# A change to a kernel

A Trainium2 kernel in raw Bass. Each change is traced through the code before it is run; then its result is given, and at the end why.

## The inputs

The reference program's inputs, by name, type and shape:

~~~text
x: float32 [2, 512, 512]
ctx_2048: float32 [2, 1024, 512]
mask_BxS2_bk0: bool [2, 1024]
mask_BxS2_ff1: float32 [2, 1024]
L0_attn_Wq: float32 [512, 512]
L0_attn_Wk: float32 [512, 512]
L0_attn_Wv: float32 [512, 512]
L0_attn_Wo: float32 [512, 512]
L0_ffn_gate_weight: float32 [16, 512]
L0_ffn_e_score_correction_bias: float32 [16]
L0_ffn_gate_proj: float32 [16, 352, 512]
L0_ffn_up_proj: float32 [16, 352, 512]
L0_ffn_down_proj: float32 [16, 512, 352]
L0_ffn_shared_gate_w: float32 [704, 512]
L0_ffn_shared_up_w: float32 [704, 512]
L0_ffn_shared_down_w: float32 [512, 704]
L1_attn_w_in: float32 [3072, 512]
L1_attn_w_out: float32 [512, 2048]
L1_attn_rms_w: float32 [512]
L1_xattn_Wq: float32 [512, 512]
L1_xattn_bq: float32 [512]
L1_xattn_Wk: float32 [512, 512]
L1_xattn_bk: float32 [512]
L1_xattn_Wv: float32 [512, 512]
L1_xattn_bv: float32 [512]
L1_xattn_Wqf: float32 [64, 32]
L1_xattn_Wkf: float32 [64, 32]
L1_xattn_Wo: float32 [512, 512]
L1_xattn_bo: float32 [512]
L1_ffn_w_shared1: float32 [512, 352]
L1_ffn_w_shared2: float32 [352, 512]
L1_ffn_w1: float32 [8, 512, 352]
L1_ffn_w2: float32 [8, 352, 512]
L1_ffn_w_router: float32 [512, 8]
~~~

## The kernel

This version passes the check below. Parts that the changes do not touch are left out, as marked.

~~~python
from contextlib import ExitStack
import concourse.bass as bass
from concourse import mybir
F32 = mybir.dt.float32
F32R = mybir.dt.float32r
BF16 = mybir.dt.bfloat16
I32 = mybir.dt.int32
U8 = mybir.dt.uint8
ALU = mybir.AluOpType
ACT = mybir.ActivationFunctionType
AX = mybir.AxisListType
P = 128
B, T, D = 2, 512, 512
NTOK = B * T
NT = NTOK // P
TT = T // P
# ... lines 17 to 25 left out
class Signal:
    def __init__(self, sem):
        self.sem, self.value, self.by, self.planned, self.raised = sem, {}, {}, 0, {}
    def plan(self, key, by=1):
        assert key not in self.value, key
        self.planned += by
        self.value[key], self.by[key] = self.planned, by
    def after(self, *key):
        return self.sem, self.value[key]
    def up(self, *key):
        step = 16 if self.by[key] >= 16 else 1
        self.raised[key] = self.raised.get(key, 0) + step
        assert self.raised[key] <= self.by[key], key
        return self.sem, step
class Chain:
    def __init__(self, sem):
        self.sem, self.n = sem, 0
    def up(self):
        self.n += 1
        return self.sem, 1
    def now(self):
        return self.sem, self.n
class Kernel:
# ... lines 49 to 55 left out
    def event(self, name, stage=""):
# ... lines 57 to 60 left out
    def constants(self, t):
        e = self.pool
        self.ones, self.earlier = self.sb("ones", [P], BF16), self.sb("earlier", [P], BF16)
        self.upto, self.full, self.number = self.sb("upto", [16, 16]), self.sb("full", [7]), self.sb("number", [64])
# ... lines 65 to 72 left out
        e.memset(self.upto[:, :, :], 1.0).then_inc(*s_ones.up())
# ... lines 74 to 85 left out
        self.pool_registers = [self.pool.alloc_register(f"expert{i}") for i in range(5)]
# ... lines 87 to 102 left out
    def sb(self, name, shape, dt=F32, scope=None):
        return (scope or self.ctx).enter_context(self.nc.sbuf_tensor(name, [P] + list(shape), dt))
def product(pe, out, lhs, rhs, first=True, last=True, check=True):
# ... lines 106 to 118 left out
class Norm:
    def __init__(self, k, name, sb, y=None, rms=None, banks=None):
# ... lines 121 to 128 left out
        self.s_shift, self.s_x, self.s_w = k.event("shift", "n"), k.event("moved", "n"), k.event("rms", "n")
# ... lines 130 to 140 left out
    def _inverse_root(self):
# ... lines 142 to 145 left out
        e.tensor_scalar(i.bitcast(I32), i.bitcast(I32), -1.0, float(0x5F3759DF), ALU.mult, ALU.add).then_inc(*d.up())
# ... lines 147 to 188 left out
    def dve_shift(self):
# ... lines 190 to 195 left out
        e.sem_inc(*self.s_shift.up(self.name))
# ... lines 197 to 277 left out
    def pool_tile(self, i):
# ... lines 279 to 283 left out
        if i == NT - 1:
            m.then_inc(*self.s_x.up(self.name))
class Attention:
    SLOTS, SR, TR, OB = 3, 4, 3, 7
# ... lines 288 to 298 left out
        sb = lambda nm, shape, dt=F32: k.sb(f"{name}_{nm}", shape, dt, s)
# ... lines 300 to 311 left out
        self.PH, self.PL = [PHL[:, i, :] for i in range(2)], [PHL[:, 2 + i, :] for i in range(2)]
        self.top, self.total, self.inv = (sb(x, [self.SLOTS, 4]) for x in ("top", "total", "inv"))
# ... lines 314 to 358 left out
    def split(self, m):
# ... lines 360 to 365 left out
        if n in self.SPLIT:
            c, ahead = self.SPLIT[n]
            if j + ahead < self.STEPS:
                of.append((j + ahead, c))
        return of
    def plan(self):
        k, N = self.k, self.name
        sig = lambda x: k.event(x, "a")
        self.s_w = [sig("w0"), sig("w1")]
        self.s_cs = sig("cs")
        self.s_turn = [sig("turn0"), sig("turn1")]
        self.s_stack = [[sig(f"stack{s}{part}") for part in range(2)] for s in range(2)]
        self.s_proj, self.s_vt, self.s_s, self.s_tp, self.s_av, self.s_out = map(sig, (
            "proj", "vt", "s", "tp", "av", "out"))
        self.s_whi, self.s_hi, self.s_vev, self.s_vhi, self.s_ex, self.s_phi, self.s_ohi, self.s_rhi = map(
            sig, ("whi", "hi", "vev", "vhi", "ex", "phi", "ohi", "rhi"))
        self.s_lo, self.s_vlo, self.s_mx, self.s_inv, self.s_plo, self.s_x, self.s_olo, self.s_p1, self.s_p3 = map(
            sig, ("lo", "vlo", "mx", "inv", "plo", "x", "olo", "p1", "p3"))
        self.s_zero, self.s_wlo, self.s_p2, self.s_nrm = map(sig, ("zero", "wlo", "p2", "nrm"))
# ... lines 385 to 402 left out
        for m in self.loops:
# ... lines 404 to 406 left out
            for x in self.fill(m):
# ... lines 408 to 438 left out
                else:
                    self.s_out.plan((N,) + x[1:])
                    self.s_x.plan((N,) + x[1:])
# ... lines 442 to 462 left out
        up, dn = slice(0, hd), slice(hd, P)
# ... lines 464 to 471 left out
        e, N = self.k.sp, self.name
# ... lines 473 to 517 left out
    def pool(self, entry):
        e, N = self.k.pool, self.name
# ... lines 520 to 528 left out
        last = self.causal[:, T - P:T]
        e.wait_ge(*self.k.g.now())
        e.affine_select(out=last, in_=last, compare_op=ALU.is_ge, fill=MASKED, base=0, pattern=[[-1, P]],
# ... lines 532 to 557 left out
        e, N = self.k.pool, self.name
# ... lines 559 to 561 left out
    def act(self, entry):
        e, N = self.k.act, self.name
# ... lines 564 to 566 left out
        for m in self.loops:
# ... lines 568 to 575 left out
            if 0 <= m < self.M:
                sl = m % self.SLOTS
                for ci, chunk in enumerate(self.CHUNKS):
                    e.wait_ge(*self.s_mx.after(N, m, chunk[-1][0]))
                    for i, off in chunk:
                        E = self.E[sl][:, self.E_AT[i]:self.E_AT[i] + P * (i + 1)]
                        x = e.activation(E, E, ACT.Exp, scale=-1.0, bias=self.top[:, sl, i:i + 1],
# ... lines 583 to 597 left out
            if 3 <= m < self.M + 3 and self.jobs[m - 3][3] == self.heads - 1:
                j, b, r, h = self.jobs[m - 3]
                e.wait_ge(*self.s_av.after(N, m - 3))
                e.activation(self.QH[:, r, b * T:b * T + T], self.k.bank[self.OB][:, :], ACT.Copy).then_inc(
                    *self.s_ohi.up(N, j, r, b))
    def _act_rotated(self, m):
        e, N = self.k.act, self.name
# ... lines 605 to 612 left out
    def _act_weights(self, j, c):
        e, N = self.k.act, self.name
        r = self.raw_slot[j, c]
        e.wait_ge(*self.s_w[r].after(N, j, c))
        if j:
            e.wait_ge(*(self.s_out.after(N, j - 1, NT - 1) if c >= self.wt else self.s_proj.after(N, j - 1, c, B - 1)))
        e.activation(self.WH[:, c, :, :], self.raw[:, r, :, :], ACT.Copy).then_inc(*self.s_whi.up(N, j, c))
    def _act_fill(self, m):
        e, N = self.k.act, self.name
# ... lines 622 to 648 left out
    def dve(self, entry, loaded=None):
        e, N, X = self.k.dve, self.name, self.k.X
# ... lines 651 to 660 left out
        for m in self.loops:
            if m == self.M and self.rotary is None:
                e.wait_ge(*self.k.s_cleared.after())
            if 0 <= m < self.M:
                sl = m % self.SLOTS
                for ci, chunk in enumerate(self.CHUNKS):
                    bank = self.k.bank[self.score_bank[m, ci]]
                    e.wait_ge(*self.s_s.after(N, m, ci))
                    for i, off in chunk:
                        w = P * (i + 1)
                        e.tensor_tensor_reduce(self.E[sl][:, self.E_AT[i]:self.E_AT[i] + w], self.causal[:, T - w:T],
                                               bank[:, off:off + w], -1.0, HUGE, ALU.add, ALU.min,
                                               self.top[:, sl, i:i + 1]).then_inc(*self.s_mx.up(N, m, i))
# ... lines 674 to 694 left out
            if 3 <= m < self.M + 3 and self.jobs[m - 3][3] == self.heads - 1:
# ... lines 696 to 698 left out
                low_part(e, self.QL[:, r, a], self.k.bank[self.OB][:, :], self.QH[:, r, a]).then_inc(
                    *self.s_olo.up(N, j, r, b))
    def _dve_rotate(self, x):
        e, N, s = self.k.dve, self.name, self.slot[x]
# ... lines 703 to 708 left out
    def _dve_fill(self, m):
        e, N, X = self.k.dve, self.name, self.k.X
        for x in self.fill(m):
# ... lines 712 to 727 left out
            else:
                _, j, g = x
                e.wait_ge(*self.s_out.after(N, j, g))
                if j:
                    e.wait_ge(*self.s_x.after(N, j - 1, g))
                elif g == 0 and self.norm.rms is not None:
                    e.wait_ge(*self.norm.s_x.after(N))
                e.tensor_tensor(X[:, g, :], bank[:, :], X[:, g, :], ALU.add).then_inc(*self.s_x.up(N, j, g))
                if j == self.STEPS - 1:
                    e.wait_ge(*self.s_x.after(N, j, g))
                    self.k.row_stats(g)
    def pe(self, entry):
        e, N = self.k.pe, self.name
# ... lines 741 to 758 left out
    def _pe_fill(self, m, emptied):
        e, N, Q = self.k.pe, self.name, self.qtiles
        y = lambda kk, a: (self.k.YH[:, kk, a], self.k.YL[:, kk, a])
        for x in self.fill(m):
# ... lines 763 to 785 left out
            else:
# ... lines 787 to 797 left out
                emptied[bk] = self.s_x.after(N, j, g)
    def _pe_scores(self, m, emptied):
        e, N = self.k.pe, self.name
# ... lines 801 to 823 left out
        e, N, sl = self.k.pe, self.name, m % self.SLOTS
# ... lines 825 to 838 left out
    def _pe_values(self, m, emptied):
        e, N = self.k.pe, self.name
# ... lines 841 to 843 left out
        if h == 0 and self.OB in emptied:
            e.wait_ge(*emptied[self.OB])
        for ci, chunk in enumerate(self.TCHUNKS):
            e.wait_ge(*self.s_plo.after(N, m, ci))
            for sblk, _ in chunk:
                a = slice(self.P_AT[sblk], self.P_AT[sblk] + T - sblk * P)
                t = product(e, self.k.bank[self.OB][:, sblk * P:T],
                            [(self.VH[:, h, b * TT + sblk, :], self.VL[:, h, b * TT + sblk, :])],
                            [(self.PH[m % 2][:, a], self.PL[m % 2][:, a])],
                            first=h == 0 and sblk == 0, last=h == self.heads - 1 and ci == 2)
        t.then_inc(*self.s_av.up(N, m))
        if h == self.heads - 1:
            emptied[self.OB] = self.s_olo.after(N, j, r, b)
    def projections_done(self):
        return self.s_proj.after(self.name, *[x[1:] for m in self.loops for x in self.fill(m) if x[0] == "P"][-1])
    def end(self):
        self.scope.close()
        return self.s_x.after(self.name, self.STEPS - 1, NT - 1)
class Memory:
    HALF = CT // 2
    def __init__(self, k, ctxT, ctx_rows, mask):
        self.k, self.ctxT, self.rows, self.mask = k, ctxT, ctx_rows, mask
        self.scale = float(D) ** -0.5
        self.scope = s = ExitStack()
        sb = lambda nm, shape, dt=F32: k.sb(f"m_{nm}", shape, dt, s)
# ... lines 869 to 871 left out
        self.ma, self.mf = sb("ma", [B, SC], U8), sb("mf", [SC])
        self.mb, self.valid, self.ones = sb("mb", [B, SC], BF16), sb("valid", [B]), sb("ones", [P], BF16)
        self.E = [sb(f"E{i}", [SC]) for i in range(2)]
        self.PH, self.PL = [sb(f"PH{i}", [SC], F32R) for i in range(2)], [sb(f"PL{i}", [SC], F32R) for i in range(2)]
        self.top, self.total = sb("top", [NT, 2]), sb("total", [NT, 2])
        self.nb, self.inv = sb("nb", [NT]), sb("inv", [NT])
        self.norm = Norm(k, "m", lambda nm, shape: sb(f"n_{nm}", shape), banks=list(range(NT)))
        sig = lambda x: k.event(x, "m")
        self.s_mask, self.s_c0, self.s_c1, self.s_r = map(sig, ("mask", "c0", "c1", "r"))
        self.s_ones, self.s_mf, self.s_mb, self.s_clo_pool, self.s_rlo_pool = map(
            sig, ("ones", "mf", "mb", "clo_pool", "rlo_pool"))
        self.s_valid, self.s_clo_dve, self.s_rlo_dve = map(sig, ("valid", "clo_dve", "rlo"))
        self.s_chi, self.s_rhi, self.s_phi, self.s_ex = map(sig, ("chi", "rhi", "phi", "ex"))
        self.s_s, self.s_tp, self.s_out = map(sig, ("s", "tp", "out"))
        self.s_nb, self.s_plo, self.s_x = map(sig, ("nb", "plo", "x"))
        self.s_mask.plan((), 32)
        self.s_ones.plan(())
        for b in range(B):
# ... lines 890 to 901 left out
        for i in range(NT):
# ... lines 903 to 906 left out
            for s_ in (self.s_out, self.s_nb, self.s_x):
# ... lines 908 to 910 left out
    def sp(self, entry):
        e = self.k.sp
        e.wait_ge(*entry)
        for b in range(B):
            e.dma_start(self.ma[:, b, :], self.mask[b].rearrange("(a n) -> a n", a=1).broadcast_to([P, SC])).then_inc(
                *self.s_mask.up())
        for b in range(B):
# ... lines 918 to 1033 left out
    def _dve_top(self, n):
        e, d, nb = self.k.dve, self.k.d, self.nb[:, n:n + 1]
        for h in range(2):
            e.wait_ge(*self.s_s.after(n, h))
            e.tensor_reduce(self.top[:, n, h:h + 1], self.k.bank[(2 * n + h) % 4][:, :], AX.X, ALU.max).then_inc(*d.up())
        e.wait_ge(*d.now())
        e.tensor_reduce(nb, self.top[:, n, :], AX.X, ALU.max, negate=True).then_inc(*d.up())
# ... lines 1041 to 1055 left out
    def _dve_add(self, i):
# ... lines 1057 to 1059 left out
        e.scalar_tensor_tensor(out=X[:, i, :], in0=self.k.bank[6 + i % 2][:, :], scalar=self.inv[:, i:i + 1], in1=X[:, i, :],
                               op0=ALU.mult, op1=ALU.add).then_inc(*self.s_x.up(i))
        e.wait_ge(*self.s_x.after(i))
# ... lines 1063 to 1088 left out
    def _pe_out(self, i, emptied):
# ... lines 1090 to 1099 left out
        emptied[bk] = self.s_x.after(i)
# ... lines 1101 to 1111 left out
    def _pe_scores(self, i, emptied):
# ... lines 1113 to 1117 left out
        for h in range(2):
# ... lines 1119 to 1121 left out
            product(e, self.k.bank[bk][:, :], [(self.k.YH[:, kk, ts], self.k.YL[:, kk, ts]) for kk in range(KD)],
                    [(self.CH[:, kk, a], self.CL[:, kk, a]) for kk in range(KD)], last=False)
# ... lines 1124 to 1128 left out
    def end(self):
        self.scope.close()
        return self.s_x.after(NT - 1)
class Mixture:
    XB, OB, UB, DB = 3, 2, 3, 3
    def __init__(self, k, name, w_up, w_down, routed, shared, gated, router, bias, top):
        self.k, self.name, self.w_up, self.w_down = k, name, w_up, w_down
        self.R, self.shared, self.gated, self.router, self.bias, self.top = routed, shared, gated, router, bias, top
        self.NR = (top * NTOK + routed * (P - 1)) // P
        self.scope = s = ExitStack()
        sb = lambda nm, shape, dt=F32: k.sb(f"{name}_{nm}", shape, dt, s)
        self.sb = sb
        R, cols = routed, INNER * (2 if gated else 1)
# ... lines 1142 to 1149 left out
        xb, ob = sb("xb", [self.XB * D]), sb("ob", [self.OB * D])
        self.xb, self.ob = ([x[:, i * D:(i + 1) * D] for i in range(n)] for x, n in ((xb, self.XB), (ob, self.OB)))
        self.scratch, self.taken = {"early": xb, "late": ob}, {"early": 0, "late": 0}
        self.XH, self.XL = sb("XH", [KD, P], F32R), sb("XL", [KD, P], F32R)
        self.gate = sb("gate", [INNER])
        self.HH, self.HL = sb("HH", [3, P], F32R), sb("HL", [3, P], F32R)
        self.rw, self.RH, self.RL = sb("rw", [KD, R]), sb("rh", [KD, R], F32R), sb("rl", [KD, R], F32R)
        self.bs, self.sc, self.den = sb("bs", [R]), sb("sc", [NT, R]), sb("den", [NT])
# ... lines 1158 to 1164 stand in the diff
        self.first, self.last = NT, NT + self.NR - 1
        self.groups = 4 if bias is not None else 1
        self.experts = [0] + [shared + g * (R // self.groups) + x for x in range(R // self.groups)
                              for g in range(self.groups)] + list(range(1, shared))
        self.plan()
    def scratched(self, name, where, shape):
        n = 1
# ... lines 1172 to 1186 left out
    def out_bank(self, n):
        return 6 if n < self.first else 6 + n % 2
# ... lines 1189 to 1192 left out
    def plan(self):
        k, N = self.k, self.name
        sig = lambda x: k.event(x, "f")
        self.s_router, self.s_bias = sig("router"), sig("bias")
        self.s_up, self.s_down = sig("up"), sig("down")
        self.s_xin = [sig(f"x_in{i}") for i in range(self.XB)]
        self.s_kept = [sig(f"kept{i}") for i in range(self.OB)]
        self.s_uhi_act, self.s_dhi_act, self.s_rhi, self.s_prob = map(sig, ("uhi_act", "dhi_act", "rhi", "prob"))
        self.s_xhi, self.s_gate, self.s_hthi = map(sig, ("xhi", "gate", "hthi"))
# ... lines 1202 to 1208 stand in the diff
        self.s_across, self.s_turned = sig("across"), sig("turned")
        self.s_logits, self.s_pos, self.s_xt, self.s_g, self.s_u, self.s_ht, self.s_out = map(
            sig, ("logits", "pos", "xt", "g", "u", "ht", "out"))
        self.s_router.plan((N,), 16)
        if self.bias is not None:
            self.s_bias.plan((N,), 16)
        else:
            self.s_shifted.plan((N,))
        for s_ in (self.s_rhi, self.s_rlo, self.s_logits, self.s_prob, self.s_chosen, self.s_pos, self.s_place,
                   self.s_owner, self.s_ends):
            s_.plan((N,))
        for b in range(B):
# ... lines 1221 to 1224 left out
        for i in range(2):
            self.s_dhi_act.plan((N, i))
        for w in range(len(self.experts)):
            self.s_up.plan((N, w), 16)
            for s_ in (self.s_ulo, self.s_dlo) + ((self.s_uhi, self.s_dhi) if w else ()):
                s_.plan((N, w))
            self.s_down.plan((N, w), 32)
# ... lines 1232 to 1250 stand in the diff
            if kind == "routed":
                self.s_xin[i % self.XB].plan((N, i), 16)
                self.s_kept[i % self.OB].plan((N, i), 16)
                for s_ in (self.s_xt, self.s_xhi, self.s_xlo):
                    s_.plan((N, i))
        for j in range(self.top):
# ... lines 1257 to 1266 stand in the diff
    def buffer(self, w):
        return (self.s_ulo.value[self.name, w]) % self.UB
    def down_buffer(self, w):
        return (self.s_dlo.value[self.name, w]) % self.DB
    def sp(self, entry):
        e, N = self.k.sp, self.name
# ... lines 1273 to 1277 left out
        for n in range(self.first - 2, self.last + 3):
            i = n + 2 - self.first
            if i < self.NR:
                if i < self.top:
                    e.wait_ge(*self.s_sent[i].after(N))
                if i >= self.XB:
                    e.wait_ge(*self.s_xt.after(N, i - self.XB))
                e.dma_start(self.xb[i % self.XB], self.k.table[i * P:i * P + P, :]).then_inc(
                    *self.s_xin[i % self.XB].up(N, i))
            i = n - 2 - self.first
            if i >= 0:
# ... lines 1289 to 1301 stand in the diff
        self._load_up(0)
        self._load_down(0)
        e.wait_ge(*self.norm.s_y.after(N, NT - 1))
        for kk in range(KD):
            e.wait_ge(*self.s_uhi_act.after(N, kk))
            m = low_part(e, self.UL[:, self.buffer(0), kk, :], self.uraw[:, kk, :], self.UH[:, self.buffer(0), kk, :])
        m.then_inc(*self.s_ulo.up(N, 0))
# ... lines 1309 to 1312 left out
        m.then_inc(*self.s_dlo.up(N, 0))
# ... lines 1314 to 1317 left out
        for j in range(self.top):
# ... lines 1319 to 1321 left out
            for i in range(NT):
                e.indirect_dma_start(out=self.k.table[0:self.NR * P, :],
                                     out_offset=bass.IndirectOffsetOnAxis(ap=self.idx[:, j, i:i + 1], axis=0),
                                     in_=self.rows[i], in_offset=None).then_inc(*self.s_sent[j].up(N))
# ... lines 1326 to 1328 left out
        e.wait_ge(*self.s_ends.after(N))
        for w in range(4, W + 1):
            if (w - 4) % 4 == 0:
                n = min(4, W + 1 - w)
                regs = self.k.pool_registers[0:n]
                self._load_bounded(e, self.k.pool_loaded[0:n], regs, self.ends[0:1, w - 4:w - 4 + n])
            e.wait_ge(self.s_out.sem, regs[(w - 4) % 4])
            e.sem_inc(*self.s_passed.up(N, w))
# ... lines 1337 to 1370 stand in the diff
            e.reg_alu(reg, x, 1, ALU.max)
    def _pool_add(self, j, i):
        e, X, row, g = self.k.pool, self.k.X, self.back[j % 2][i], self.k.g
        e.wait_ge(*self.s_got[j % 2][i].after(self.name, j))
        e.tensor_scalar(row, row, self.wj[:, j, i:i + 1], 0.0, ALU.mult, ALU.add).then_inc(*g.up())
        e.wait_ge(*g.now())
        if j:
            e.wait_ge(*self.added[j - 1, i])
        e.tensor_tensor(X[:, i, :], X[:, i, :], row, ALU.add).then_inc(*g.up())
        self.added[j, i] = g.now()
    def _gather(self, j, i):
        self.k.pool.indirect_dma_start(
            out=self.back[j % 2][i], out_offset=None, in_=self.k.table[0:self.NR * P, :],
            in_offset=bass.IndirectOffsetOnAxis(ap=self.idx[:, j, i:i + 1], axis=0)).then_inc(
            *self.s_got[j % 2][i].up(self.name, j))
    def halves(self):
        return (slice(0, P), slice(0, 2)), (slice(0, 96), slice(2, 3))
    def _load_up(self, w):
        e, N = self.k.pool, self.name
        if w:
            e.wait_ge(*self.s_ulo.after(N, w - 1))
        e.dma_start(self.uraw[:, :, :], self.w_up[self.experts[w]]).then_inc(*self.s_up.up(N, w))
# ... lines 1393 to 1395 left out
    def _load_down(self, w):
        e, N, x = self.k.pool, self.name, self.experts[w]
        if w:
            e.wait_ge(*self.s_dlo.after(N, w - 1))
# ... lines 1400 to 1402 left out
    def _up(self, w):
        e, N, b = self.k.pool, self.name, self.buffer(w)
# ... lines 1405 to 1407 left out
        low_part(e, self.UL[:, b, :, :], self.uraw[:, :, :], self.UH[:, b, :, :]).then_inc(*self.s_ulo.up(N, w))
        if w + 1 < len(self.experts):
            self._load_up(w + 1)
    def _down(self, w):
        e, N, b = self.k.pool, self.name, self.down_buffer(w)
# ... lines 1413 to 1419 left out
        m.then_inc(*self.s_dlo.up(N, w))
        if w + 1 < len(self.experts):
            self._load_down(w + 1)
    def act(self, entry):
        e, N, bank = self.k.act, self.name, self.k.bank
# ... lines 1425 to 1435 left out
        for n in range(len(self.steps)):
            if n == self.first:
# ... lines 1438 to 1442 left out
            if self.first <= n < self.last:
                self._act_rows(n + 1 - self.first)
# ... lines 1445 to 1451 left out
        e, N = self.k.act, self.name
        e.wait_ge(*self.s_across.after(N, b))
        e.activation(self.ob[b][0:self.R, :], self.k.bank[4 + b][0:self.R, :], ACT.Copy).then_inc(*self.s_turned.up(N, b))
    def _act_rows(self, i):
        e, N = self.k.act, self.name
        e.wait_ge(*self.s_xt.after(N, i))
        if i >= 1:
            e.wait_ge(*(self.s_u if self.gated else self.s_g).after(N, self.first + i - 1))
# ... lines 1460 to 1462 left out
        e, N, b, db = self.k.act, self.name, self.buffer(0), self.down_buffer(0)
# ... lines 1464 to 1477 left out
    def dve(self, entry):
        e, N, X, bank = self.k.dve, self.name, self.k.X, self.k.bank
# ... lines 1480 to 1485 left out
        adds, done = self.adds, 0
# ... lines 1487 to 1489 left out
        for n in range(len(self.steps) + 1):
            if n == self.first:
                self._evict(n - 1)
                self._dve_rows(0)
            if n < len(self.steps) and self.gated:
# ... lines 1495 to 1500 left out
            if self.first <= n < self.last:
                self._dve_rows(n + 1 - self.first)
            if n >= 1 and n != self.first:
                self._evict(n - 1)
            if n < len(self.steps):
                e.wait_ge(*self.s_hthi.after(N, n))
                for ps, cs, src in self._transposed():
                    m = low_part(e, self.HL[ps, cs, :], src, self.HH[ps, cs, :])
                m.then_inc(*self.s_htlo.up(N, n))
            if n < NT:
                self._some(routing, 200 if n == NT - 1 else 10 if self.gated else 7)
# ... lines 1512 to 1520 stand in the diff
        for _ in range(n):
            next(steps, None)
    def _dve_rows(self, i):
        e, N = self.k.dve, self.name
        e.wait_ge(*self.s_xhi.after(N, i))
        low_part(e, self.XL[:, :, :], self.k.bank[0][:, :].rearrange("p (c t) -> p c t", c=KD),
                 self.XH[:, :, :]).then_inc(*self.s_xlo.up(N, i))
    def _evict(self, n):
        e, N, X = self.k.dve, self.name, self.k.X
        kind, x, i = self.steps[n]
        e.wait_ge(*self.s_out.after(N, n))
        if kind == "shared":
            if i in self.x_last:
                e.wait_ge(*self.x_last[i])
            e.tensor_tensor(X[:, i, :], self.k.bank[self.out_bank(n)][:, :], X[:, i, :], ALU.add).then_inc(*self.s_ev.up(N, n))
            self.x_last[i] = self.s_ev.after(N, n)
        else:
            if i >= self.OB:
                e.wait_ge(*self.s_kept[i % self.OB].after(N, i - self.OB))
            e.tensor_copy(self.ob[i % self.OB], self.k.bank[self.out_bank(n)][:, :]).then_inc(*self.s_ev.up(N, n))
    def _add(self, j, i):
        e, N, X = self.k.dve, self.name, self.k.X
        e.wait_ge(*self.s_got[j % 2][i].after(N, j))
        e.wait_ge(*self.x_last[i])
        e.scalar_tensor_tensor(out=X[:, i, :], in0=self.back[j % 2][i], scalar=self.wj[:, j, i:i + 1], in1=X[:, i, :],
                               op0=ALU.mult, op1=ALU.add).then_inc(*self.s_x.up(N, j, i))
        self.x_last[i] = self.s_x.after(N, j, i)
        if j == self.top - 1 and self.bias is not None:
            e.wait_ge(*self.x_last[i])
            self.k.row_stats(i)
    def _ranks(self, v, same, before, ge, top):
# ... lines 1552 to 1567 left out
        e.tensor_scalar(before, before, 0.5 - top, None, ALU.is_ge).then_inc(*d.up())
# ... lines 1569 to 1574 left out
    def _largest(self, v, above):
        e, d, R, top = self.k.dve, self.k.d, self.R, self.top
        best, nth, both = self.banked(0, 384, [NT, 8]), self.banked(7, 256, [NT, R]), self.banked(7, 384, [NT, R])
        of, equal = self.scratched("of", "early", [NT]), self.scratched("equal", "early", [NT, R])
# ... lines 1579 to 1583 left out
        least = best[:, :, top - 1:top].broadcast_to([P, NT, R])
# ... lines 1585 to 1598 left out
        e.scalar_tensor_tensor(out=both, in0=nth, scalar=float(top), in1=equal, op0=ALU.is_le,
# ... lines 1600 to 1604 left out
    def _route(self):
        e, d, N, R = self.k.dve, self.k.d, self.name, self.R
        early = lambda name, shape: self.scratched(name, "early", shape)
# ... lines 1608 to 1610 left out
        self.go, chosen = self.banked(7, P, [NT, R]), early("chosen", [NT, R])
# ... lines 1612 to 1617 left out
        kept = self.taken["early"]
        if self.bias is not None:
# ... lines 1620 to 1622 left out
            ch, pair, gs = early("ch", [NT, R]), early("pair", [NT * G, 6]), early("gs", [NT, G])
            gt, before = early("gt", [NT * G, S_]), self.banked(0, 320, [NT, G])
            ge = [early(f"ge{i}", [NT, G]) for i in range(2)]
# ... lines 1626 to 1652 left out
        else:
            factor = 1.0
            mx = early("mx", [NT])
# ... lines 1656 to 1672 left out
        C, self.taken["early"] = chosen, kept
# ... lines 1674 to 1683 left out
        order = late("order", [NT, R])
        e.wait_ge(*d.now())
        e.tensor_tensor(order, nth, mine, ALU.mult).then_inc(*d.up())
        yield
        more, tiles, below = early("more", [R, 7]), self.banked(0, 480, [R]), early("below", [R, R])
        end, before, place = late("end", [R]), early("before", [R]), late("place", [NT, R])
# ... lines 1690 to 1700 left out
        e.scalar_tensor_tensor(out=below, in0=tiles.rearrange("p (a r) -> p a r", a=1).broadcast_to([P, R, R]),
                               scalar=1.0, in1=self.k.upto[:, 0:R, 0:R], op0=ALU.add, op1=ALU.mult).then_inc(*d.up())
        yield
        e.wait_ge(*d.now())
        e.tensor_reduce(end, below, AX.X, ALU.add).then_inc(*d.up())
        yield
        e.wait_ge(*d.now())
        e.scalar_tensor_tensor(out=before, in0=end, scalar=1.0, in1=tiles, op0=ALU.subtract,
# ... lines 1709 to 1711 left out
        e.scalar_tensor_tensor(out=place, in0=before.rearrange("p (a r) -> p a r", a=1).broadcast_to([P, NT, R]),
                               scalar=float(P), in1=self.k.bank[0][:, 0:NT * R].rearrange("p (t r) -> p t r", r=R),
# ... lines 1714 to 1716 left out
        one, spot = [ones[:, 0:NT, :], ones[:, NT:, :]], late("spot", [self.top, NT])
        e.wait_ge(*self.s_place.after(N))
        for j in range(self.top):
            if j >= 2:
                e.wait_ge(*self.s_idx.after(N, j - 2))
            e.scalar_tensor_tensor(out=one[j % 2], in0=order, scalar=float(j + 1), in1=place,
# ... lines 1723 to 1730 left out
        yield from self._tables(end, ones, late("count", [self.NR]))
# ... lines 1732 to 1750 left out
        for j in range(self.top):
            e.wait_ge(*d.now())
            e.scalar_tensor_tensor(out=one[j % 2], in0=order, scalar=float(j + 1), in1=share,
# ... lines 1754 to 1756 left out
            e.tensor_reduce(self.wj[:, j, :], one[j % 2], AX.X, ALU.add).then_inc(*d.up())
            yield
        e.wait_ge(*d.now())
    def _tables(self, end, ones, count):
        e, d, N, R, NR = self.k.dve, self.k.d, self.name, self.R, self.NR
        past = ones[:, :, :].rearrange("p n r -> p (n r)").bitcast(BF16).rearrange("p (n r) -> p n r", r=R)
        e.tensor_scalar(self.ends[0:1, 0:R], end[0:1, :], float(self.s_out.value[N, NT - 1]), None, ALU.add).then_inc(
# ... lines 1764 to 1771 stand in the diff
            if a:
                e.wait_ge(*d.now())
            e.tensor_tensor(past[0:1, 0:n, :], self.k.number[0:1, a:a + n].rearrange("p (s a) -> p s a", a=1).broadcast_to([1, n, R]),
                            end[0:1, :].rearrange("p (a r) -> p a r", a=1).broadcast_to([1, n, R]), ALU.is_ge).then_inc(*d.up())
            yield
            e.wait_ge(*d.now())
            e.tensor_reduce(count[0:1, a:a + n], past[0:1, 0:n, :], AX.X, ALU.add).then_inc(*d.up())
            yield
        e.wait_ge(*d.now())
        e.tensor_scalar(self.owner[0:1, 0:NR], count[0:1, 0:NR], float(R - 1), float(self.s_ulo.value[N, 1]), ALU.min,
                        ALU.add).then_inc(*self.s_owner.up(N))
        yield
    def pe(self, entry):
        e, N, bank = self.k.pe, self.name, self.k.bank
        e.wait_ge(*entry)
        self.norm.pe(self._pe_logits)
        for b in range(B):
            self._pe_turn_logits(b)
        emptied = {i: self.norm.s_lo.after(N, NT - 4 + i) for i in range(4)}
        emptied.update({4 + b: self.s_turned.after(N, b) for b in range(B)})
        emptied[7] = self.s_place.after(N)
        at = {}
        for n in range(len(self.steps) + 1):
            if n == self.first:
                self._pe_down(n - 1, at, emptied)
                self._pe_rows(0, emptied)
            if n < len(self.steps):
# ... lines 1799 to 1801 left out
            if self.first <= n < self.last:
                self._pe_rows(n + 1 - self.first, emptied)
            if n >= 1 and n != self.first:
                self._pe_down(n - 1, at, emptied)
            if n < len(self.steps):
# ... lines 1807 to 1813 left out
        e, N = self.k.pe, self.name
# ... lines 1815 to 1822 left out
        e, N, R = self.k.pe, self.name, self.R
# ... lines 1824 to 1831 left out
    def _pe_turn_logits(self, b):
        e, N, R = self.k.pe, self.name, self.R
# ... lines 1834 to 1837 left out
        if b == B - 1:
            m.then_inc(*self.s_logits.up(N))
    def _pe_places(self, emptied):
        e, N, R = self.k.pe, self.name, self.R
# ... lines 1842 to 1851 left out
    def _weights_at(self, n, at):
        e, N = self.k.pe, self.name
        kind, x, i = self.steps[n]
        if kind == "shared":
            w = 0 if x == 0 else len(self.experts) - 1
            if i == 0:
                e.wait_ge(*self.s_ulo.after(N, w))
# ... lines 1859 to 1863 left out
        if i % 8 == 0:
            m = min(8, self.NR - i)
            self._load_bounded(e, self.k.pe_loaded[0:m], self.k.pe_registers[i // 8 % 2][0:m], self.owner[0:1, i:i + m])
        reg = self.k.pe_registers[i // 8 % 2][i % 8]
        v = e.snap(reg, min_val=1, max_val=64)
        e.wait_ge(self.s_ulo.sem, reg)
        at[n] = (reg, bass.ds(v % self.UB, 1), bass.ds(v % self.DB, 1))
    def _pe_up(self, n, at, emptied):
        e, N, bank = self.k.pe, self.name, self.k.bank
        kind, x, i = self.steps[n]
        self._weights_at(n, at)
        buf = at[n][1]
        if kind == "shared":
# ... lines 1877 to 1882 left out
        for x, done in ((0, self.s_g), (1, self.s_u)) if self.gated else ((0, self.s_g),):
# ... lines 1884 to 1886 left out
            product(e, bank[bk][:, 0:INNER], lhs, [(flat(self.UH[:, buf, kk, a]), flat(self.UL[:, buf, kk, a]))
                                                   for kk in range(KD)]).then_inc(*done.up(N, n))
            emptied[bk] = (self.s_hid if x else self.s_gate).after(N, n)
    def _pe_down(self, n, at, emptied):
        e, N, bk = self.k.pe, self.name, self.out_bank(n)
        kind, x, i = self.steps[n]
        reg, _, buf = at[n]
        if reg is None:
            if i == 0:
                e.wait_ge(*self.s_dlo.after(N, 0 if x == 0 else len(self.experts) - 1))
        else:
            e.wait_ge(self.s_dlo.sem, reg)
# ... lines 1899 to 1906 left out
        emptied[bk] = self.s_ev.after(N, n)
    def done(self, i):
        return self.s_x.after(self.name, self.top - 1, i)
    def end(self):
        self.scope.close()
        return self.s_x.after(self.name, self.top - 1, NT - 1)
class Linear:
# ... lines 1914 to 1916 left out
    def __init__(self, k, t, free):
# ... lines 1918 to 1920 left out
        sb = lambda nm, shape, dt=F32: k.sb(f"lin_{nm}", shape, dt, s)
# ... lines 1922 to 1925 left out
        self.W = {"k": (W1H, W1L), "v": (W2H, W2L), "q": (W1H, W1L), "o": (W2H, W2L)}
# ... lines 1927 to 1939 left out
        self.acc = sb("acc", [B * NP, 2 * VA])
        self.zerob = sb("zerob", [3 * 4 * VA], BF16)
        self.kvH, self.kvL = sb("kvH", [B * NP, 2 * VA], F32R), sb("kvL", [B * NP, 2 * VA], F32R)
# ... lines 1943 to 1950 left out
        sig = lambda x: k.event(x, "l")
        self.s_w, self.s_small, self.s_fr, self.s_ctx, self.s_am, self.s_bo = map(
            sig, ("w", "small", "fr", "ctx", "am", "bo"))
        self.s_frz, self.s_zero, self.s_flo, self.s_wlo_pool, self.s_clo_pool = map(
            sig, ("frz", "zero", "flo", "wlo", "clo_pool"))
        self.s_whi, self.s_fhi, self.s_chi, self.s_khi, self.s_vhi, self.s_kfhi = map(
            sig, ("whi", "fhi", "chi", "hi", "vhi", "kfhi"))
        self.s_kvhi, self.s_qhi, self.s_qfhi, self.s_ohi = map(sig, ("kvhi", "qhi", "qfhi", "ohi"))
        self.s_wlo_dve, self.s_clo_dve, self.s_klo, self.s_v, self.s_kf, self.s_vlo, self.s_kflo = map(
            sig, ("wlo_dve", "clo_dve", "lo", "v", "kf", "vlo", "kflo"))
        self.s_acc, self.s_kvlo, self.s_qlo, self.s_qflo, self.s_o, self.s_olo, self.s_x = map(
            sig, ("acc", "kvlo", "qlo", "qflo", "o", "olo", "x"))
        self.s_k, self.s_vp, self.s_f, self.s_c, self.s_sum = map(sig, ("proj", "vt", "av", "xt", "ht"))
        self.s_q, self.s_qf, self.s_read, self.s_ot, self.s_out = map(sig, ("g", "u", "s", "ot", "out"))
# ... lines 1965 to 1976 left out
        for b in range(B):
# ... lines 1978 to 1998 left out
        for b in range(B):
# ... lines 2000 to 2005 left out
            for i in range(TT):
# ... lines 2007 to 2009 left out
                for s_ in (self.s_ot, self.s_ohi, self.s_olo, self.s_out, self.s_x):
# ... lines 2011 to 2015 left out
    def weights(self, x, kk, a):
        return self.W[x][0][:, kk, a], self.W[x][1][:, kk, a]
# ... lines 2018 to 2028 left out
    def sp(self, entry):
# ... lines 2030 to 2044 left out
        for b in range(B):
# ... lines 2046 to 2062 left out
        for event, which in ((self.s_clo_pool, self.pools(b, h)), (self.s_clo_dve, range(KD))):
# ... lines 2064 to 2066 left out
    def pool(self, entry):
# ... lines 2068 to 2080 left out
        for b in range(B):
# ... lines 2082 to 2101 left out
    def act(self, entry):
# ... lines 2103 to 2108 left out
        for b in range(B):
            if b:
                self._context_high(b, 0, range(KD))
            for i in range(CT):
                if i == 2:
                    self._context_high(b, 1, range(KD))
                if b == B - 1 and i == CT - 2:
# ... lines 2116 to 2134 left out
        e.wait_ge(*self.s_c.after(B - 1, CT - 1))
        for b in range(B):
# ... lines 2137 to 2159 left out
    def _sums_high(self):
        e = self.k.act
        e.wait_ge(*self.s_acc.after(B - 1, 7))
# ... lines 2163 to 2165 left out
    def _weights_high(self, x, which):
        e = self.k.act
        e.wait_ge(*self.s_w.after(x))
        for kk in which:
            e.activation(self.W[x][0][:, kk, :], self.raws(x)[:, kk, :], ACT.Copy).then_inc(*self.s_whi.up(x, kk))
# ... lines 2171 to 2183 left out
    def dve(self, entry):
# ... lines 2185 to 2192 left out
        for b in range(B):
# ... lines 2194 to 2196 left out
            for i in range(CT):
# ... lines 2198 to 2203 left out
                if b == B - 1 and i == CT - 1:
# ... lines 2205 to 2222 left out
        for b in range(B):
# ... lines 2224 to 2238 left out
            for i in range(TT + 2):
# ... lines 2240 to 2245 left out
                if i >= 2:
                    x = X[:, b * TT + i - 2, :]
                    e.wait_ge(*self.s_out.after(b, i - 2))
                    e.tensor_tensor(x, bank[2 + i % 2][:, :], x, ALU.add).then_inc(*self.s_x.up(b, i - 2))
                    e.wait_ge(*self.s_x.after(b, i - 2))
# ... lines 2251 to 2259 left out
        before = (b, i - 1) if i else (b - 1, CT - 1)
# ... lines 2261 to 2294 left out
    def pe(self, entry):
# ... lines 2296 to 2298 left out
        for b in range(B):
# ... lines 2300 to 2314 left out
        for b in range(B):
# ... lines 2316 to 2327 left out
    def _pe_keys(self, b, h, emptied):
# ... lines 2329 to 2333 left out
        for c in range(KD):
            if c in emptied:
                e.wait_ge(*emptied[c])
            for kk in range(KD):
                if b == 0 and h == 0 and c == 0:
                    e.wait_ge(*self.s_clo_dve.after(0, 0, kk))
                m = product(e, self.k.bank[c][:, :], [self.weights("k", kk, slice(c * P, c * P + P))],
                            [(self.CH[:, kk, hs], self.CL[:, kk, hs])], first=kk == 0, last=kk == KD - 1)
# ... lines 2342 to 2428 left out
    def _pe_project(self, b, i, emptied):
# ... lines 2430 to 2437 left out
        emptied[r] = self.s_x.after(b, i)
    def end(self):
        self.scope.close()
        return self.s_x.after(B - 1, TT - 1)
def program(nc, t):
    with ExitStack() as ctx:
# ... lines 2444 to 2448 left out
        s_zero, s_ident, s_identb, s_end = (k.event(x) for x in ("zeroed", "ident", "identb", "stored"))
# ... lines 2450 to 2467 left out
        k.ahead = ExitStack()
        k.context_ahead(t["ctxT"])
        entry = None
        stages = (
                lambda: Attention(k, "a0", t["a0_qkv"], t["a0_wo"], heads=4, qtiles=1, hd=32),
                lambda: Memory(k, t["ctxT"], t["ctx"], t["mem_mask"]),
                lambda: Mixture(k, "f0", t["f0_up"], t["f0_down"], routed=16, shared=2, gated=True,
                                router=t["f0_router"], bias=t["f0_bias"], top=6),
                lambda: Attention(k, "a1", t["a1_qkv"], t["a1_wo"], heads=2, qtiles=4, hd=64, rotary=t["rotary"],
                                  rms=t["rms_w"]),
                lambda: Linear(k, t, stage.projections_done()),
                lambda: Mixture(k, "f1", t["f1_up"], t["f1_down"], routed=8, shared=1, gated=False,
                                router=t["f1_router"], bias=None, top=2))
        for make in stages:
            stage = make()
            stage.sp(entry)
            stage.pool(entry)
            stage.act(entry)
            if entry is None:
                stage.dve(entry, loaded)
            else:
                stage.dve(entry)
            stage.pe(entry)
# ... lines 2491 to 2497 stand in the diff
        k.sp.wait_ge(*s_end.after())
_OUT = [((B, T, D), "float32")]
def _laid_out(i):
    import numpy as np
    c = np.ascontiguousarray
    def by_rows(w):
        return w.reshape(KD, P, -1).transpose(1, 0, 2)
    def qkv(wq, wk, wv):
        steps = np.stack([np.concatenate([by_rows(x) for x in parts], axis=2) for parts in zip(wq, wk, wv)])
        return c(steps.reshape(4, P, KD, -1, P).transpose(0, 1, 3, 2, 4))
# ... lines 2508 to 2510 left out
    a["ctxT"] = c(ctx.transpose(0, 2, 1).reshape(B, KD, P, SC).transpose(0, 2, 1, 3))
    a["ctx"] = c(ctx.reshape(B, CT, P, D).transpose(0, 2, 1, 3))
# ... lines 2513 to 2530 left out
    up = np.stack(two(i["L0_ffn_shared_up_w"]) + list(i["L0_ffn_up_proj"]))
# ... lines 2532 to 2548 left out
    a["l_mask"] = i["mask_BxS2_ff1"].reshape(B, CT, P).transpose(0, 2, 1)
# ... lines 2550 to 2562 left out
~~~

## The check

Each version is built for the chip and then run in the instruction-level simulator with its race detector on. The run must end, and the outputs must be finite and agree with the reference within bounds. A version can fail by a data race, a semaphore race, a deadlock, NaN or inf, wrong values, a read of memory that it has not written, or a refusal by the build. The simulator fills memory that was never written with NaN and refuses most reads of bytes that still belong to an earlier tile.

## Change 1, to the kernel above

~~~diff
--- before.py
+++ after.py
@@ -1158,7 +1158,7 @@
         self.chosen = sb("chosen", [NT + 1, R], BF16)
         self.idx = sb("idx", [top, NT], mybir.dt.uint32)
         self.wj = sb("wj", [top, NT])
-        self.owner, self.ends = sb("owner", [64], mybir.dt.int32), sb("ends", [R + 2], mybir.dt.int32)
+        self.owner, self.ends = sb("owner", [64], mybir.dt.int32), sb("ends", [R + top], mybir.dt.int32)
         self.norm = Norm(k, name, lambda nm, shape: sb(f"n_{nm}", shape), self.rows)
         self.steps = [("shared", 0, i) for i in range(NT)] + [("routed", None, i) for i in range(self.NR)] + [
             ("shared", x, i) for x in range(1, shared) for i in range(NT)]
@@ -1202,7 +1202,7 @@
         self.s_uhi, self.s_ulo, self.s_dhi, self.s_dlo = map(sig, ("uhi", "ulo", "dhi", "dlo"))
         self.s_sent = [sig(f"sent{j}") for j in range(6)]
         self.s_got = [[sig(f"got{x}_{i}") for i in range(NT)] for x in range(2)]
-        self.s_passed = sig("passed")
+        self.s_passed, self.s_stored = sig("passed"), sig("stored")
         self.s_rlo, self.s_shifted, self.s_chosen, self.s_place, self.s_idx, self.s_owner, self.s_ends = map(
             sig, ("rlo", "shifted", "chosen", "place", "idx", "owner", "ends"))
         self.s_xlo, self.s_hid, self.s_htlo, self.s_ev, self.s_x = map(sig, ("xlo", "hid", "htlo", "ev", "x"))
@@ -1232,19 +1232,16 @@
         W = len(self.experts)
         for w in range(self.UB + 1, W + 1):
             self.s_passed.plan((N, w))
-            if w == min(self.R - self.top + 4, W):
-                self.s_passed.plan((N, "early", 0))
-            if w == (W - 1 if self.shared > 1 else W):
-                self.s_passed.plan((N, "early", 1))
+        for j in range(self.top):
+            self.s_passed.plan((N, "choice", j))
+        for i in range(self.NR):
+            self.s_stored.plan((N, i))
         for j in range(self.top):
             self.s_idx.plan((N, j))
             self.s_sent[j].plan((N,), 16 * NT)
         for n, (kind, _, i) in enumerate(self.steps):
             for s_ in (self.s_gate, self.s_hthi, self.s_htlo, self.s_ev, self.s_g, self.s_ht, self.s_out):
                 s_.plan((N, n))
-            if n == self.last and self.shared == 1:
-                for t in range(self.OB):
-                    self.s_ev.plan((N, "landed", t))
             if self.gated:
                 self.s_hid.plan((N, n))
                 self.s_u.plan((N, n))
@@ -1257,10 +1254,9 @@
             for i in range(NT):
                 self.s_got[j % 2][i].plan((N, j), 16)
         self.ahead = 2 if self.shared > 1 else 0
-        first = min(2, self.top)
-        self.order = [(j, i) for j in range(first) for i in range(NT)] + [
-            (j, i) for b in range(B) for j in range(first, self.top) for i in range(b * TT, b * TT + TT)]
-        self.adds = [x for x in self.order if x[0] >= self.ahead]
+        self.adds = [(j, i) for j, b in ([(2, 0), (3, 0), (2, 1), (4, 0), (3, 1), (5, 0), (4, 1), (5, 1)] if self.ahead
+                                         else [(j, b) for j in range(self.top) for b in range(B)])
+                     for i in range(b * TT, b * TT + TT)]
         for j, i in self.adds:
             self.s_x.plan((N, j, i))
         self.added = {}
@@ -1289,13 +1285,13 @@
                 e.wait_ge(*self.s_ev.after(N, self.first + i))
                 e.dma_start(self.k.table[i * P:i * P + P, :], self.ob[i % self.OB]).then_inc(
                     *self.s_kept[i % self.OB].up(N, i))
-    def sp_landed(self):
+                if i:
+                    self._stored(i - 1)
+        self._stored(self.NR - 1)
+    def _stored(self, i):
         e, N = self.k.sp, self.name
-        e.wait_ge(*self.s_ev.after(N, self.last))
-        for t in range(self.OB):
-            i = self.NR - self.OB + t
-            e.wait_ge(*self.s_kept[i % self.OB].after(N, i))
-            e.sem_inc(*self.s_ev.up(N, "landed", t))
+        e.wait_ge(*self.s_kept[i % self.OB].after(N, i))
+        e.sem_inc(*self.s_stored.up(N, i))
     def pool(self, entry):
         e, N, W = self.k.pool, self.name, len(self.experts)
         e.wait_ge(*entry)
@@ -1337,34 +1333,34 @@
             if w < W:
                 self._up(w)
                 self._down(w)
-            if w == min(self.R - self.top + 4, W):
-                for j in range(self.top):
-                    e.wait_ge(*self.s_sent[j].after(N))
-                self._gather_early(0)
-            if w == W - 1 and self.shared > 1:
-                self._gather_early(1)
-        if self.shared == 1:
-            self._gather_early(1)
-        else:
-            for j in range(self.ahead):
-                for i in range(NT):
-                    self._pool_add(j, i)
-            for i in range(self.OB):
-                e.wait_ge(*self.s_kept[i].after(N, [t for t in range(self.NR) if t % self.OB == i][-1]))
-        for j, i in self.order[2 * NT:]:
-            e.wait_ge(*(self.added[j - 2, i] if j - 2 < self.ahead else self.s_x.after(N, j - 2, i)))
-            self._gather(j, i)
-    def _gather_early(self, j):
-        e, N, W = self.k.pool, self.name, len(self.experts)
-        if j:
-            e.wait_ge(*self.s_ulo.after(N, W - 1))
-            e.wait_ge(*self.s_dlo.after(N, W - 1))
-        reg = self.k.pool_registers[4]
+        for j in range(self.top):
+            e.wait_ge(*self.s_sent[j].after(N))
+        for j in range(2):
+            self._choice_stored(j)
+            if j:
+                e.wait_ge(*self.s_ulo.after(N, W - 1))
+                e.wait_ge(*self.s_dlo.after(N, W - 1))
+            for i in range(NT):
+                self._gather(j, i)
+        for j in range(self.ahead):
+            for i in range(NT):
+                self._pool_add(j, i)
+            self._choice_stored(j + 2)
+            for i in range(NT):
+                e.wait_ge(*self.added[j, i])
+                self._gather(j + 2, i)
+        for b in range(B):
+            for j in range(4, self.top):
+                if b == 0:
+                    self._choice_stored(j)
+                for i in range(b * TT, b * TT + TT):
+                    e.wait_ge(*self.s_x.after(N, j - 2, i))
+                    self._gather(j, i)
+    def _choice_stored(self, j):
+        e, reg = self.k.pool, self.k.pool_registers[4]
         self._load_bounded(e, self.k.pool_loaded[0:1], [reg], self.ends[0:1, self.R + j:self.R + j + 1])
-        e.wait_ge(self.s_ev.sem, reg)
-        e.sem_inc(*self.s_passed.up(N, "early", j))
-        for i in range(NT):
-            self._gather(j, i)
+        e.wait_ge(self.s_stored.sem, reg)
+        e.sem_inc(*self.s_passed.up(self.name, "choice", j))
     def _load_bounded(self, e, loaded, to, of):
         e.reg_load(loaded, of)
         for reg, x in zip(to, loaded):
@@ -1512,9 +1508,10 @@
             if n == self.last and self.ahead:
                 self.x_last.update({i: self.added[self.ahead - 1, i] for i in range(NT)})
             if n > self.last + 1:
-                for j, i in adds[done:done + 4]:
+                upto = min(5 * (n - self.last - 1), len(adds) - (len(self.steps) - n))
+                for j, i in adds[done:upto]:
                     self._add(j, i)
-                done = min(done + 4, len(adds))
+                done = upto
         for j, i in adds[done:]:
             self._add(j, i)
     def _some(self, steps, n):
@@ -1764,8 +1761,8 @@
             *d.up())
         yield
         x = R - self.top
-        e.tensor_scalar(self.ends[0:1, R:R + 2], end[0:1, x:x + 2], float(self.s_ev.value[N, NT - 1] + self.OB), None,
-                        ALU.add).then_inc(*self.s_ends.up(N))
+        e.tensor_scalar(self.ends[0:1, R:], end[0:1, x:], float(self.s_stored.value[N, 0] - 1), None, ALU.add).then_inc(
+            *self.s_ends.up(N))
         yield
         for a in range(0, NR, 4 * NT):
             n = min(4 * NT, NR - a)
@@ -2491,7 +2488,6 @@
             entry = stage.end()
             if make is stages[1]:
                 k.ahead.close()
-        stage.sp_landed()
         for i in range(NT):
             k.sp.wait_ge(*stage.done(i))
             k.sp.dma_start(rows(t["out"])[:, i:i + 1, :], k.X[:, i:i + 1, :]).then_inc(*s_end.up())
~~~

### Trace

1. Hunks in order.
- `ends` grows from `[R + 2]` to `[R + top]` int32: 18 to 22 columns for f0, still 10 for f1.
- New signal `s_stored = sig("stored")`.
- `s_passed` loses its "early" keys and gains ("choice", j). `s_stored` gets NR keys, and `s_ev` loses "landed".
- `order` is removed and `adds` is rebuilt, which sets the order of `s_x`.
- SP: `_stored(i - 1)` runs in the loop and once after it. `sp_landed` is removed.
- Pool: gathers into `back[j % 2][i]` all move behind the expert loop. `_choice_stored` waits on `s_stored` through register 4.
- DVE: the pace of `_add` changes, using `upto`.
- `_tables`: `ends[R:]` is filled from `end[x:]` on the base of `s_stored`.
- `program`: the call of `sp_landed` is removed.

2. Extents. f0 has R=16, top=6, so x=10. `end[0:1, 10:]` has 6 columns and `ends[0:1, 16:]` has 6. f1 has R=8, top=2, so x=6, with 2 and 2. `_choice_stored` reads `ends[R + j]`, at most column 21 of 22. Pool waits on `s_ends`, which this write raises, so each new column is written before it is read. The row grows by 16 bytes.

3. Is `end[R - top + j]` a safe bound for choice j? `order` is `nth` times `mine`, and the loops match it with `float(j + 1)`. If `nth` counts chosen experts in index order, choice j can be at most expert R-top+j, since top-1-j chosen experts must follow it. The old code used `end[x:x + 2]` for j=0,1, the same formula. Tile n belongs to the count of ends with n >= end, so `end` is an exclusive tile bound. The last choice waits for `end[R-1]`, which covers all used tiles.

4. Base. `s_stored.value[N, 0] - 1` is the count before this stage. For f0 NR = (6144+2032)//128 = 63. For f1 NR = (2048+1016)//128 = 23. With the keys of the two mixtures alone the bases are 0 and 63. A wait for base+end is met when tiles 0..end-1 are stored. The largest target is 63, then 86, both reachable.

5. SP loop for f0: first=8, last=70, n runs 6..72. The store index n-10 runs from 0 (n=10) to 62 (n=72). At index 0 nothing is marked. At index 31 `_stored(30)` follows the store of 31. At index 62 `_stored(61)` runs, and `_stored(62)` follows the loop. All 63 keys are raised once, in plan order. Each `sem_inc` stands behind `wait_ge(*self.s_kept[i % self.OB].after(N, i))`. The Trainium skill's DMA page says the full completion increment means the data has landed, so the count is sound. Loads are issued four tiles ahead of stores, and the extra wait needs only a DMA already issued, so SP cannot stop itself.

6. Could different increments meet a wait on `s_stored`? All its increments come from SP in order. f1's SP begins with its entry wait on the last `s_x` of the stage before it, which follows the last DVE add. The passing `s_ev` wait through register 4 had the same single-engine form.

7. The name: `k.event("stored")` already exists in `program` for `s_end`, with stage "". The new one passes stage "f". Would they share one semaphore? Linear reuses names such as "proj" and "ht", which suggests sharing across stages. If `s_end` shared it and were planned first, the base would exceed what SP raises and Pool would hang. The body of `event` and the plan of `s_end` are left out, so this stays open. The explicit different stage argument is the only printed distinction.

8. `s_passed`. Keys w=4..W are planned first, then choice 0..top-1. Pool raises every w in the loop, then choices 0 and 1. For f0 it raises 2 and 3 in the `ahead` loop, then 4 and 5 while b == 0. Each occurs once, in plan order. For f1 `range(4, 2)` is empty, so only choices 0 and 1 arise, both planned.

9. Slots of `back`. Gather(0) and gather(1) follow all `s_sent`, and gather(1) also follows `s_ulo` and `s_dlo` of W-1. Gather(2, i) overwrites `back[0][i]` after `added[0, i]`; gather(3, i) after `added[1, i]`. Gathers 4 and 5 wait for `s_x` of j-2, the DVE read of the same slot. Each reader had waited for the previous `s_got`, so one DMA per `s_got` semaphore is in flight and the skill's warning about shared DMA semaphores does not bite.

10. DVE order in f0: (2,b0),(3,b0),(2,b1),(4,b0),(3,b1),(5,b0),(4,b1),(5,b1), four tiles each, 32 adds. Pool gathers 4b0, 5b0, 4b1, 5b1. Gather 4b0 needs adds 2b0; 5b0 needs 3b0; 4b1 needs 2b1; 5b1 needs 3b1. DVE reaches (4,b0) after 2b0, (5,b0) after 3b0, and (4,b1) after both b1 groups. Pool can be held at 4b1 only by 2b1, which precedes (4,b0). No cycle.

11. `upto`: len(steps)=79, last=70, n=72..79. Values are min(5,25)=5, 10, 15, 20, min(25,28)=25, min(30,30)=30, min(35,31)=31, min(40,32)=32. It never decreases or exceeds 32. Adds for j>=2 run on DVE while later shared tiles are evicted. Does an early add collide with Pool in X? `x_last` is set at n=70 to `added[1, i]`, and `_add` waits for it. The later `_evict` of that tile waits for the add's `s_x`. `row_stats` runs at j=5: the fifth add j=5 group starts at position 20, so (5,0) is the 21st, at trip five (n=76), when tiles 0..4 are evicted. (5,3), the 24th, is in the same trip, with tile 3 evicted in trip four. The 29th to 32nd are (5,4)..(5,7): 29 and 30 fall in trip six, with tiles 4 and 5 evicted; the 31st is in trip seven with tile 6; the 32nd in trip eight with tile 7. Every statistic sees the full X.

12. Correction of trip contents: `_evict(n - 1)` at n=72 handles step 71, which is shared tile 0, so trip six holds tiles 0..5. The coverage in step 11 stands.

13. Deadlock through DVE: shared evictions wait for Pool's `added[1]`, and Pool first waits for choices 0, 1 and 2. These need stores of routed tiles, whose last eviction is at n=71, before any shared wait. Choices 3 to 5 need the same stores only. This closes.

14. f1: steps end at last, so the `n > self.last + 1` branch is never taken and the final loop does all 16 adds. Both gathers exist. `end()` names (1, 7), the last add; in f0 (5, 7) is also last. The output's `done(i)` waits cover all adds, which cover all gathers, and Pool's waits ahead of the gathers are now on `s_stored`, so losing `sp_landed` leaves no wait unserved.

15. Weighing. The riskiest new access is the gather of table rows while SP still stores later tiles. `e.wait_ge(self.s_stored.sem, reg)` closes it, behind SP's `s_kept` wait. The printed lines show no fault. The unresolved risk is the name "stored", which would give a hang if shared with an earlier-planned `s_end`. The forecast is a pass.

Verdict before the run: it passes the check (chance of passing: 72 in 100).

### Result

The version passed the check. It also gave the right result on a Trainium2 chip.

## Why change 1 passed

A near version failed with a data race:

~~~text
RaceCondition: Single-core race (core 0)
WRITE(a1_KL) without proper synchronization with prior op READ(f0_DH) which is PE instruction #5005, but this WRITE is only synchronized with PE instructions through #4996.
Prior Instruction I-17812 :  PE Matmult out=[dt.float32@bank6_set:[[512, 128], [1, 512]]] in=[dt.float32r@f0_DH_set+1024:[[4608, 96], [1, 512]], dt.float32r@f0_HL_set+256:[[384, 96], [1, 128]]] start_tensor_calc=False stop_tensor_calc=True tile_size=(128, 128) tile_position=(0, 0)  update:S[out]++1
Current Instruction I-18312 :  PL Memset wait:S[x]>=72 out=[dt.float32@a1_KL_set:[[2048, 128], [1, 2048]]] mode=Const constant=0 
~~~

From that version to this one:

~~~diff
--- before.py
+++ after.py
@@ -1509,7 +1509,8 @@
                 self.x_last.update({i: self.added[self.ahead - 1, i] for i in range(NT)})
             if n > self.last + 1:
-                for j, i in adds[done:done + 5]:
+                upto = min(5 * (n - self.last - 1), len(adds) - (len(self.steps) - n))
+                for j, i in adds[done:upto]:
                     self._add(j, i)
-                done = min(done + 5, len(adds))
+                done = upto
         for j, i in adds[done:]:
             self._add(j, i)
~~~

The fragile place is the end of f0. The next stage's `entry` is f0's `s_x` for (5, 7), so that add must follow the last eviction, the DVE's wait for PE's last read of `DH`. There are 79 steps and `last` is 70, so adds run in eight trips, n=72 to 79. The second argument of `min`, `len(adds) - (len(self.steps) - n)`, keeps one add for each trip still to come. The totals are 5, 10, 15, 20, 25, 30, 31, 32. The 32nd add therefore follows `_evict(78)`, which waits for `s_out` of step 78. The kernel before the change got this from four adds a trip: 32 adds fill eight trips.

The near version takes five flat and reaches 32 at n=78, one trip before `_evict(78)`. Its message fits: `a1_KL` is cleared after `S[x]>=72`, synchronized only through PE #4996, while #5005, a matmul that updates `S[out]`, may still read `f0_DH`. #5005 is likely in step 78's group. There `row_stats(7)` would also precede shared tile 7's last addition (not run separately). The deciding rule comes from the code and the message: where the next stage's write is ordered only by the completion that releases a stage's memory, that completion must follow every engine's last read of the bytes it reuses.

The trace in hindsight. The forecast was right. Step 11 decided it, by working out the cap and placing (5, 7) in trip eight, but it used this only for `row_stats`. No step tied the last `s_x` to PE's last read of `DH`, and step 15 named the gather as the riskiest access. Step 11 writes "min(25,28)=25"; at n=76 the second term is 32-3=29, and the result is still 25. Step 6 says the old `s_ev` wait "had the same single-engine form"; DVE raised `s_ev` in `_evict`, and SP raised its "landed" keys in `sp_landed`. Step 6 also rests on a left-out entry wait in SP. Step 3 assumed how `nth` is built, and step 7 left the name "stored" open; the pass shows neither did harm in this run.

To carry over. When work that raises a stage's final semaphore is re-paced among other steps, count the trips and check that the last raise still follows the last wait on every engine reading memory the next stage reuses.
